# A change to a kernel

A Trainium2 kernel in raw Bass. Each change is traced through the code before it is run; then its result is given, and at the end why.

## The inputs

From the reference program:

~~~python
kernel_name = 'mk_conv_seq_d2_conv_nchw512_r4_034d18'
~~~

The reference program's inputs, by name, type and shape:

~~~text
x: float32 [32, 128, 32, 32]
L0_conv_W_theta: float32 [64, 128]
L0_conv_b_theta: float32 [64]
L0_conv_W_phi: float32 [64, 128]
L0_conv_b_phi: float32 [64]
L0_conv_W_fuse: float32 [128, 128]
L0_conv_b_fuse: float32 [128]
L1_conv_gn_w: float32 [128]
L1_conv_gn_b: float32 [128]
L1_conv_q_w: float32 [128, 128]
L1_conv_q_b: float32 [128]
L1_conv_k_w: float32 [128, 128]
L1_conv_k_b: float32 [128]
L1_conv_v_w: float32 [128, 128]
L1_conv_v_b: float32 [128]
L1_conv_p_w: float32 [128, 128]
L1_conv_p_b: float32 [128]
~~~

## The kernel

This version passes the check below. Parts that the changes do not touch are left out, as marked.

~~~python
from contextlib import ExitStack
from collections import namedtuple
from math import log
import concourse.bass as bass
from concourse import mybir
F32 = mybir.dt.float32
F32R = mybir.dt.float32r
F16 = mybir.dt.float16
ALU = mybir.AluOpType
ACT = mybir.ActivationFunctionType
AX = mybir.AxisListType
C = 128
D = 64
P = 128
HALF = 512
EPS = 1e-5
GROUPS = 32
SLOTS = 16
PHASE = 8
GROUP = 4
PV_LAG = 6
OUT_LAG = 10
Y_LAG = 2
TURNED = 3
COPIED = 0
LO_SLOTS = {0: 2, 4: 7, 8: 10, 12: 14}
PART = (0, 1, 0, 2, 1, 0, 1, 2) * 2
PARTS = 3
PAIRS = 3
E_SCALE = 32768.0
V_TOP = 16384.0
BOUND_MIN = 1e-20
NORM_MAX = 64.0
BOUNDS = {"pv": 1, "q": 2, "k": 3}
UNITS = {0: "gn1", 1: "gn2", 2: "v1", 4: "k0", 5: "k1", 6: "q0", 7: "q1", 8: "w0", 9: "w1", 10: "tp0", 12: "tp1",
         14: "mx", 15: "v0"}
STAGE = {"v1": 0, "k0": 1, "k1": 0, "q0": 1, "q1": 0, "w0": 1, "w1": 0, "v0": 1}
SPLIT_LAG = {"v1": 2, "k0": 1, "k1": 1, "q0": 1, "q1": 1, "w0": 1, "w1": 2, "v0": 1}
STAGES = 2
XR_SLOT = 0
XS_SLOT = 1
X_MAX_SLOT = 7
X_SLOT = 8
X_LO_SLOTS = (9, 11)
H_SLOT = 2
H_LO_SLOTS = (3, 4)
RES_SLOTS = (5, 12)
PHI_SLOTS = {11: "tp0", 13: "tp1"}
INS = ["x", "w_theta_t", "w_phi_t", "w_fuse_t", "q_w_t", "k_w_t", "p_w_t", "v_w", "vectors", "ident",
       "group_avg"]
B_TP, B_FUSE, B_Q, B_K, B_V, B_P, GN_W, GN_B = range(8)
It = namedtuple("It", "i like round")
def attention_pair(nc: bass.Bass, x, w_theta_t, w_phi_t, w_fuse_t, q_w_t, k_w_t, p_w_t, v_w, vectors,
                   ident_in, group_avg_in, y):
    NB, _, N = x.shape
    KB = N // P
    assert N == PHASE * P == 2 * HALF and NB >= 8
    def tile_at(g):
        i, s = divmod(g, SLOTS)
        return int(0 <= i < NB) if s < PHASE else int(1 <= i <= NB)
    def group_at(g):
        return int(g % GROUP == GROUP - 1 and tile_at(g))
    def crossed_at(g):
        return int(tile_at(g) and g % GROUP not in (TURNED, COPIED))
    def copied_at(g):
        return int(tile_at(g) and g % GROUP == COPIED)
    def turned_at(g):
        return int(tile_at(g) and g % GROUP == TURNED)
    def unit_at(g):
        i, s = divmod(g, SLOTS)
        name = UNITS.get(s)
        if name in ("tp0", "tp1", "v0", "mx"):
            return int(-1 <= i <= NB - 2)
        if name == "v1":
            return int(0 <= i < NB)
        return int(name is not None and 1 <= i <= NB)
    def kind_at(kinds):
        return lambda g: int(UNITS.get(g % SLOTS, "-")[0] in kinds and unit_at(g))
    tp_at, staged_at, mx_at = kind_at("t"), kind_at("qkvw"), kind_at("m")
    taken_at = kind_at("gtqkvw")
    def gn1_at(g):
        return int(UNITS.get(g % SLOTS) == "gn1" and unit_at(g))
    def h_at(g):
        i, s = divmod(g, SLOTS)
        return int(s == H_SLOT and 1 <= i <= NB)
    def x_at(g):
        i, s = divmod(g, SLOTS)
        return int(s == X_SLOT and -1 <= i <= NB - 2)
    def xr_at(g):
        i, s = divmod(g, SLOTS)
        return int(s == XR_SLOT and 0 <= i < NB)
    def out0_at(g):
        return int(group_at(g - OUT_LAG + 3) and (g - OUT_LAG) % SLOTS < PHASE)
    def out1_at(g):
        return int(group_at(g - OUT_LAG + 3) and (g - OUT_LAG) % SLOTS >= PHASE)
    def count(what, i, s):
        return sum(what(g) for g in range(-SLOTS, SLOTS * i + s))
    def value(at, it):
        now = at(it.like)
        if isinstance(it.i, int):
            return now
        return it.round * (at(it.like + 1) - now) + now
    def before(what, it, s):
        return value(lambda i: count(what, i, s), it)
    def here(what, it, s):
        return bool(what(SLOTS * it.like + s))
    def part(s):
        return PART[s % SLOTS]
    def part_before(i, s):
        g = SLOTS * i + s
        return next((p for p in range(g - 1, -1, -1) if tile_at(p) and part(p) == part(g)), None)
    def until_part_before(kind, it, s):
        return value(lambda i: count(kind, 0, (part_before(i, s) or 0) + 1), it)
    def same_pair(s):
        return lambda g: int(tile_at(g) and g % GROUP == s % GROUP)
    def same_group(s):
        return lambda g: int(group_at(g) and g // GROUP % 2 == s // GROUP % 2)
    def or_none(value):
        return max(value, 0) if isinstance(value, int) else value
    def et_free(it, s):
        return value(lambda i: count(group_at, i - 1, s - s % GROUP + GROUP), it)
    def iterations(eng, body, first):
        for i in range(first, 2):
            body(It(i, i, 0))
        with eng.Fori(0, NB - 3) as j:
            body(It(j + 2, 2, j))
        for i in range(NB - 1, NB + 2):
            body(It(i, i, 0))
    with ExitStack() as ctx:
        def sb(name, shape, dt=F32):
            return ctx.enter_context(nc.sbuf_tensor(name, shape, dt))
        def ps(name, shape):
            return ctx.enter_context(nc.psum_tensor(name, shape, F32))
        def sem(name):
            return ctx.enter_context(nc.semaphore(name))
# ... lines 136 to 138 left out
        vec_ready = sb("vec_ready", [C, 3])
# ... lines 140 to 155 left out
        h_hi, h_lo = sb("h_hi", [C, N], F16), sb("h_lo", [C, N], F16)
        theta2 = sb("theta2", [C, N], F32R)
        phi2 = sb("phi2", [C, 2, N], F32R)
        q_hi, q_lo = sb("q_hi", [C, N], F32R), sb("q_lo", [C, N], F32R)
        k_hi, k_lo = sb("k_hi", [C, N], F32R), sb("k_lo", [C, N], F32R)
        v_hi = [sb(f"v_hi{n}", [P, KB, C], F16) for n in range(2)]
        v_lo = [sb(f"v_lo{n}", [P, KB, C], F16) for n in range(2)]
        stage = sb("stage", [P, STAGES, HALF])
        e = sb("e", [P, N])
        e_copied = sb("e_copied", [P, N])
        neg_shifted, log_e = sb("neg_shifted", [P, 1]), sb("log_e", [P, 1])
        e_factors = sb("e_factors", [P, GROUP])
        pair = sb("pair", [P, PAIRS, 2, N], F16)
# ... lines 169 to 178 left out
        unscale = {n: sb(f"unscale_{n}", [P, 1]) for n in "qk"}
        rden_row = sb("rden_row", [P, 2, HALF])
        rden_dram = nc.dram_tensor("rden_dram", (2, P, GROUP), F32).ap()
# ... lines 182 to 186 left out
        m_ps = ps("m_ps", [C, HALF])
# ... lines 188 to 199 left out
        s_scores = sem("scores_ready")
# ... lines 201 to 205 left out
        s_copied_hi, s_copied = sem("copied_pair_hi_ready"), sem("copied_pair_ready")
        s_pair_t = [sem(f"pair_transposed{n}") for n in range(PAIRS)]
# ... lines 208 to 214 left out
        s_taken = sem("value_product_taken")
        s_x1 = sem("x1_ready")
        s_y = sem("y_ready")
        s_unit = sem("unit_ready")
        s_evac = sem("unit_taken_by_act")
        s_theta = sem("theta_hi_ready")
        s_tp = sem("theta_phi_ready")
        s_w_abs = sem("weights_abs_ready")
        s_gn_abs, s_h_bound, s_h_max = sem("gn_abs_ready"), sem("h_bound_ready"), sem("h_max_ready")
        s_h_part, s_h_scale, s_gn_scaled = sem("h_part_ready"), sem("h_scale_ready"), sem("gn_scaled_ready")
# ... lines 225 to 230 left out
        s_clamped = [sem(f"bound_clamped{n}") for n in range(4)]
        s_scale = [sem(f"value_scale_ready{n}") for n in range(4)]
        s_den = sem("den_scaled_ready")
        s_phi = sem("phi_twice")
        s_split_hi = sem("unit_split_hi")
        s_split = sem("unit_split")
        s_xhi = sem("x_hi_ready")
        s_xsplit = sem("x_split")
# ... lines 239 to 243 left out
        s_hhi = sem("h_hi_ready")
        s_h32 = sem("h_ready")
        s_carrier = sem("wait_carrier")
        s_h = sem("h_split")
        block = ctx.enter_context(nc.Block())
        LOADS0 = ((w_tp[:, 0:D], w_theta_t), (w_tp[:, D:C], w_phi_t), (vec[:, :], vectors), (w_f[:, :], w_fuse_t))
        LOADS = ((ident[:, :], ident_in), (p_t[:, :], p_w_t), (v_n[:, :], v_w), (w_q[:, :], q_w_t),
                 (w_k[:, :], k_w_t), (group_avg[:, :], group_avg_in))
        def bounds_ps(n):
            return s_ps[:, PARTS - 1, (n - 1) * C:n * C]
        SPLITS = (("tp", w_tp), ("f", w_f), ("q", w_q), ("k", w_k), ("pv", w_pv))
        @block.sync
        def _(sp):
# ... lines 257 to 261 left out
            def batch(t, b):
                return t[b] if isinstance(b, int) else t[bass.ds(b, 1)].rearrange("a c n -> c (a n)")
            def transposes(it, s):
                if here(crossed_at, it, s - 2):
                    move(it, s - 2, crossed_at, s_pair)
                for t in [t for t in LO_SLOTS if LO_SLOTS[t] == s - 1]:
                    move(it, t, copied_at, s_copied)
            def move(it, t, kind, ready):
                if not here(kind, it, t):
                    return
                r = t % GROUP
                sp.wait_ge(ready, before(kind, it, t) + 1)
                sp.sem_inc(s_carrier)
                sp.wait_ge(s_pv, et_free(it, t))
                sp.sem_inc(s_carrier)
                sp.dma_start_transpose(et[:, t // GROUP % 4, r, :, :],
                                       pair[:, r, :, :].rearrange("q a n -> q (a n)")).then_inc(s_pair_t[r], 16)
            def reciprocals_out(it, s):
                first = s - 6
                if not (first % GROUP == 0 and here(tile_at, it, first)):
                    return
                n, g = before(group_at, it, first), first // GROUP % 2
                sp.wait_ge(s_rden, n + 1)
                sp.sem_inc(s_carrier)
                sp.wait_ge(s_rden_row[g], 16 * before(same_group(first), it, first))
                sp.sem_inc(s_carrier)
                sp.dma_start(rden_dram[g], rden[:, g, :]).then_inc(s_rden_dram[g], 16)
            def reciprocals_in(it, s):
                first = s - 7
                if not (first % GROUP == 0 and here(tile_at, it, first)):
                    return
                n, g = before(group_at, it, first), first // GROUP % 2
                sp.wait_ge(s_rden_dram[g], 16 * before(same_group(first), it, first) + 16)
                sp.sem_inc(s_carrier)
                sp.wait_ge(s_taken, or_none(n - 1))
                sp.sem_inc(s_carrier)
                sp.dma_start(rden_row[:, g, :],
                             rden_dram[g].rearrange("q t -> (q t)").partition_broadcast(P)).then_inc(s_rden_row[g], 16)
            def image_loads(it, s):
                if s == XS_SLOT and here(x_at, it, X_SLOT) and it.like != -1:
                    sp.wait_ge(s_xsplit, 2 * before(x_at, it, 0))
                    sp.sem_inc(s_carrier)
                    sp.wait_ge(s_x_max, before(x_at, it, 0))
                    sp.sem_inc(s_carrier)
                    sp.wait_ge(s_xr, before(xr_at, it, XS_SLOT))
                    sp.sem_inc(s_carrier)
                    sp.dma_start(xs[:, :], batch(x, it.i + 1)).then_inc(s_xs, 16)
            def stores(it, s):
                out = s - Y_LAG - 1
                if not here(out1_at, it, out):
                    return
                half = (out - OUT_LAG + PHASE) // GROUP
                cols = slice(half * HALF, (half + 1) * HALF)
                sp.wait_ge(s_y, before(out1_at, it, out) + 1)
                sp.sem_inc(s_carrier)
                sp.dma_start(batch(y, it.i - 2)[:, cols], y_sb[:, cols]).then_inc(s_store[half], 16)
            def phi_copies(it, s):
                unit = next((u for u, name in UNITS.items() if name == PHI_SLOTS.get(s)), None)
                if unit is None or not here(tp_at, it, unit):
                    return
                half = int(UNITS[unit][-1])
                cols = slice(half * HALF, (half + 1) * HALF)
                sp.wait_ge(s_tp, before(tp_at, it, unit) + 1)
                sp.sem_inc(s_carrier)
                sp.dma_start(phi2[0:D, :, cols].bitcast(F32), phi2[D:C, :, cols].bitcast(F32)).then_inc(s_phi, 16)
            def body(it):
                for s in range(SLOTS):
                    reciprocals_in(it, s)
                    transposes(it, s)
                    reciprocals_out(it, s)
                    image_loads(it, s)
                    stores(it, s)
                    phi_copies(it, s)
            iterations(sp, body, first=-1)
            for half in range(2):
                sp.wait_ge(s_store[half], 16 * NB)
        @block.tensor
        def _(pe):
            pe.wait_ge(s_weights, 2)
            def product(out, terms, start=True, stop=True):
                for n, (lhs_t, rhs) in enumerate(terms):
                    mm = pe.matmul(out, lhs_t, rhs, start=start and n == 0, stop=stop and n == len(terms) - 1)
                return mm
            def scores(it, s, half):
                if not here(tile_at, it, s):
                    return
                if half == 0:
                    last = part_before(it.like, s)
                    if last is not None and copied_at(last):
                        pe.wait_ge(s_exp, until_part_before(tile_at, it, s))
                    if last is not None and crossed_at(last):
                        pe.wait_ge(s_pair, until_part_before(crossed_at, it, s))
                    if last is not None and turned_at(last):
                        pe.wait_ge(s_tlo, until_part_before(turned_at, it, s))
                    if s == 0:
                        pe.wait_ge(s_phi, 16 * before(tp_at, it, 0))
                    if s == PHASE:
                        pe.wait_ge(s_split, before(staged_at, it, 7))
                    if s == PHASE + GROUP:
                        pe.wait_ge(s_split, before(staged_at, it, 8))
                out = s_ps[:, part(s), half * HALF:(half + 1) * HALF]
                t = s % PHASE
                qs, ks = slice(t * P, (t + 1) * P), slice(half * HALF, (half + 1) * HALF)
# ... lines 365 to 369 left out
                if half == 1:
                    mm.then_inc(s_scores, 1)
            def transposes(it, s):
                t = s - 1
                if not here(turned_at, it, t):
                    return
                pe.wait_ge(s_exp, before(tile_at, it, t) + 1)
                for kb in range(KB):
                    mm = pe.transpose(s_ps[:, part(t), kb * P:(kb + 1) * P], e[:, kb * P:(kb + 1) * P], ident[:, :])
                mm.then_inc(s_tr, 1)
            def values(it, s):
                quarter = (s - PV_LAG) % GROUP
                first = s - PV_LAG - quarter
                if not here(tile_at, it, first):
                    return
                layer = int(first % SLOTS >= PHASE)
                if quarter == 0:
                    for r in range(PAIRS):
                        pe.wait_ge(s_pair_t[r], 16 * before(same_pair(r), it, first + GROUP))
                    pe.wait_ge(s_tlo, before(turned_at, it, first + GROUP))
                    if first % SLOTS == 0:
                        pe.wait_ge(s_split, before(staged_at, it, first + 3))
                    if first % SLOTS == PHASE:
                        pe.wait_ge(s_split, before(staged_at, it, first + 4))
                    pe.wait_ge(s_taken, before(group_at, it, first))
                g = first // GROUP % 4
                for kb in (2 * quarter, 2 * quarter + 1):
                    mm = product(o_ps[:, :], [(v_hi[layer][:, kb, :], et[:, g, :, kb, :]),
# ... lines 398 to 400 left out
                if quarter == 3:
                    mm.then_inc(s_pv, 1)
            def unit(it, s):
                if not here(unit_at, it, s):
                    return
                name = UNITS[s]
                pe.wait_ge(s_evac, before(taken_at, it, s))
                pe.wait_ge(s_tp, before(tp_at, it, s))
                pe.wait_ge(s_bound[0], before(mx_at, it, s))
                if name == "gn1":
                    pe.wait_ge(s_mv, before(gn1_at, it, s) + 1)
# ... lines 412 to 415 left out
                elif name == "mx":
                    pe.wait_ge(s_w_abs, 1)
                    pe.wait_ge(s_x_row, before(mx_at, it, s) + 1)
                    mm = pe.matmul(m_ps[:, 0:C], x_max_row[:, :], w_f_abs[:, :], start=True, stop=True)
                else:
                    half = int(name[-1])
                    if name[0] in "tv":
                        pe.wait_ge(s_xsplit, 2 * before(x_at, it, s) - 1 + half)
                        hi, lo, w = x_hi, x_lo, w_hl["tp" if name[0] == "t" else "f"]
                    else:
                        pe.wait_ge(s_h, 2 * before(h_at, it, s) - 1 + half)
                        hi, lo, w = h_hi, h_lo, w_hl[{"k": "k", "q": "q", "w": "pv"}[name[0]]]
                    if name[0] in "vw":
                        for b in range(GROUP):
                            px = slice((GROUP * half + b) * P, (GROUP * half + b + 1) * P)
                            mm = product(m_ps[:, b * C:(b + 1) * C], [(hi[:, px], w[:, 0, :]), (lo[:, px], w[:, 0, :]),
                                                                      (hi[:, px], w[:, 1, :])])
                    else:
                        px = slice(half * HALF, (half + 1) * HALF)
                        mm = product(m_ps[:, :], [(w[:, 0, :], hi[:, px]), (w[:, 0, :], lo[:, px]),
                                                  (w[:, 1, :], hi[:, px])])
                mm.then_inc(s_unit, 1)
            def body(it):
                for s in range(SLOTS):
                    scores(it, s, 0)
                    scores(it, s, 1)
                    unit(it, s)
                    transposes(it, s)
                    values(it, s)
# ... lines 445 to 459 left out
        def _(act):
# ... lines 461 to 467 left out
            def take_unit(it, s):
                if not here(taken_at, it, s):
                    return
                name = UNITS[s]
                act.wait_ge(s_unit, before(unit_at, it, s) + 1)
                if name == "gn1":
                    nc.scalar.activation(gmv[:, :], m_ps[:, 0:2], ACT.Copy).then_inc(s_evac, 1)
                    return
                if name == "gn2":
                    nc.scalar.activation(gvar[:, :], m_ps[:, 0:1], ACT.Identity,
                                         bias=gmv[:, 1:2]).then_inc(s_evac, 1)
                    return
                if name[0] == "t":
                    cols = slice(int(name[-1]) * HALF, (int(name[-1]) + 1) * HALF)
                    act.wait_ge(s_scores, before(tile_at, it, PHASE))
                    nc.scalar.activation(theta2[0:D, cols], m_ps[0:D, :], ACT.Identity,
                                         bias=vec_ready[0:D, 0:1]).then_inc(s_theta, 1)
                    nc.scalar.activation(phi2[D:C, 0, cols], m_ps[D:C, :], ACT.Identity,
                                         bias=vec_ready[D:C, 0:1]).then_inc(s_evac, 1)
                    return
                act.wait_ge(s_split, or_none(before(staged_at, it, s) + 1 - STAGES))
                to = stage[:, STAGE[name], :]
                if name[0] == "v":
                    act.wait_ge(s_scale[0], before(mx_at, it, s))
                    nc.scalar.activation(to, m_ps[:, :], ACT.Identity, scale=v_scale[0][:, 0:1]).then_inc(s_evac, 1)
                elif name[0] == "w":
                    nc.scalar.activation(to, m_ps[:, :], ACT.Copy, scale=1 / V_TOP).then_inc(s_evac, 1)
                else:
                    bias = vec_ready[:, 1:2] if name[0] == "q" else vec[:, B_K:B_K + 1]
                    nc.scalar.activation(to, m_ps[:, :], ACT.Identity, scale=unscale[name[0]][:, 0:1],
                                         bias=bias).then_inc(s_evac, 1)
            def inputs_hi(it, s):
                if here(h_at, it, s):
                    act.wait_ge(s_gn, before(h_at, it, s) + 1)
                    act.wait_ge(s_unit, before(unit_at, it, 0))
                    nc.scalar.activation(h_hi[:, :], x1[:, :], ACT.Identity, scale=gn_a[:, 0:1],
                                         bias=gn_b[:, 0:1]).then_inc(s_hhi, 1)
            def exponentials(it, s):
                t = s - 1
# ... lines 507 to 523 left out
            def turned_hi(it, s):
                t = s - 2
                if not here(turned_at, it, t):
                    return
                act.wait_ge(s_tr, before(turned_at, it, t) + 1)
                act.wait_ge(s_pv, et_free(it, t))
                nc.scalar.activation(et[:, t // GROUP % 4, TURNED, 0:KB, :],
                                     s_ps[:, part(t), :].rearrange("k (b q) -> k b q", b=KB), ACT.Copy,
                                     scale=E_SCALE).then_inc(s_thi, 1)
            def pair_hi(it, s):
                t = s - 1
                if not here(tile_at, it, t) or here(turned_at, it, t):
                    return
                n, r = before(tile_at, it, t), t % GROUP
                act.wait_ge(s_exp, n + 1)
                act.wait_ge(s_pair_t[r], 16 * before(same_pair(t), it, t))
                if here(copied_at, it, t):
                    nc.scalar.activation(pair[:, r, 0, :], e_copied[:, :], ACT.Copy).then_inc(s_copied_hi, 1)
                    return
                nc.scalar.activation(pair[:, r, 0, :], s_ps[:, part(t), :], ACT.Copy,
                                     scale=E_SCALE).then_inc(s_pair_hi, 1)
            def body(it):
                for s in range(SLOTS):
                    turned_hi(it, s)
                    exponentials(it, s)
                    pair_hi(it, s)
                    take_unit(it, s)
                    inputs_hi(it, s)
# ... lines 552 to 564 left out
        def _(dve):
            def split_weights(n):
                name, w = SPLITS[n]
                nc.vector.tensor_copy(w_hl[name][:, 0, :], w[:, :]).then_inc(s_whi, 1)
                dve.wait_ge(s_whi, n + 1)
                hi = w_hl[name][:, 0, :]
                nc.vector.tensor_tensor(w_hl[name][:, 1, :], w[:, :], hi if name in BOUNDS else hi.bitcast(F32),
                                        ALU.subtract).then_inc(s_weights, 1)
            def absolute(to, of, sem):
                nc.vector.scalar_tensor_tensor(out=to, in0=of, scalar=-1.0, in1=of, op0=ALU.mult,
                                               op1=ALU.max).then_inc(sem, 1)
            def largest_bound(layer, src):
                nc.vector.tensor_reduce(bound[layer][:, :], src, AX.X, ALU.max).then_inc(s_bound[layer], 1)
            def value_scale(layer, n):
                dve.wait_ge(s_bound[layer], n)
                nc.vector.tensor_scalar(clamped[layer][:, :], bound[layer][:, :], BOUND_MIN, 1 / V_TOP, ALU.max,
                                        ALU.mult).then_inc(s_clamped[layer], 1)
                dve.wait_ge(s_clamped[layer], n)
                dve.sem_inc(s_carrier)
                nc.vector.reciprocal(v_scale[layer][:, :], clamped[layer][:, :]).then_inc(s_scale[layer], 1)
# ... lines 585 to 603 left out
            def maxima(it, s):
                t = s - 1
                if not here(tile_at, it, t):
                    return
                dve.wait_ge(s_scores, before(tile_at, it, t) + 1)
                nc.vector.tensor_reduce(neg_max[:, t % 4:t % 4 + 1], s_ps[:, part(t), :], AX.X, ALU.max,
                                        negate=True).then_inc(s_max, 1)
            def take_lo(it, s):
                t = s - 2
                if not here(tile_at, it, t) or here(copied_at, it, t):
                    return
                r = t % GROUP
                if here(turned_at, it, t):
                    blocks = et[:, t // GROUP % 4, TURNED, :, :]
                    dve.wait_ge(s_thi, before(turned_at, it, t) + 1)
                    nc.vector.scalar_tensor_tensor(out=blocks[:, KB:2 * KB, :],
                                                   in0=s_ps[:, part(t), :].rearrange("k (b q) -> k b q", b=KB),
                                                   scalar=E_SCALE, in1=blocks[:, 0:KB, :],
                                                   op0=ALU.mult, op1=ALU.subtract).then_inc(s_tlo, 1)
                    return
                dve.wait_ge(s_pair_hi, before(crossed_at, it, t) + 1)
                nc.vector.scalar_tensor_tensor(out=pair[:, r, 1, :], in0=s_ps[:, part(t), :], scalar=E_SCALE,
                                               in1=pair[:, r, 0, :], op0=ALU.mult,
                                               op1=ALU.subtract).then_inc(s_pair, 1)
            def reciprocals(it, s):
                first = s - 6
                if not (first % GROUP == 0 and here(tile_at, it, first)):
                    return
                n, g = before(group_at, it, first), first // GROUP % 2
                layer = int(first % SLOTS >= PHASE)
                dve.wait_ge(s_exp, before(tile_at, it, first + GROUP))
                dve.wait_ge(s_scale[layer], 1 if layer else before(mx_at, it, first))
                nc.vector.scalar_tensor_tensor(out=den_scaled[:, :], in0=den[:, g, :], scalar=v_scale[layer][:, 0:1],
                                               in1=e_factors[:, :], op0=ALU.mult, op1=ALU.mult).then_inc(s_den, 1)
                dve.wait_ge(s_den, n + 1)
                dve.wait_ge(s_rden_dram[g], 16 * before(same_group(first), it, first))
                nc.vector.reciprocal(rden[:, g, :], den_scaled[:, :]).then_inc(s_rden, 1)
            def normalised(it, s):
                first = s - OUT_LAG
                half, g = first // GROUP % 2, first // GROUP % 2
                cols = slice(half * HALF, (half + 1) * HALF)
                if not (here(out0_at, it, s) or here(out1_at, it, s)):
                    return
                n = before(group_at, it, first)
                dve.wait_ge(s_pv, n + 1)
                dve.wait_ge(s_rden_row[g], 16 * before(same_group(first), it, first) + 16)
                if here(out0_at, it, s):
                    dve.wait_ge(s_h32, before(h_at, it, s))
                    dve.wait_ge(s_hhi, before(h_at, it, s))
                    dve.wait_ge(s_copy[half], before(h_at, it, s))
                else:
                    m = before(lambda g: out1_at(g) and (g - OUT_LAG) // GROUP % 2 == half, it, s)
                    dve.wait_ge(s_store[half], 16 * m)
                to = x1 if here(out0_at, it, s) else y_sb
                nc.vector.tensor_tensor(to[:, cols].rearrange("c (t q) -> c t q", t=GROUP),
                                        o_ps[:, :].rearrange("c (t q) -> c t q", t=GROUP),
                                        rden_row[:, g, :].rearrange("c (q t) -> c t q", t=GROUP),
                                        ALU.mult).then_inc(s_taken, 1)
            def statistics(it, s, half):
                if not (here(out0_at, it, s) and (s - OUT_LAG) // GROUP % 2 == half):
                    return
                n = before(out0_at, it, s)
                dve.wait_ge(s_x1, n + 1)
                nc.vector.bn_stats(stats[:, half, :], x1[:, half * HALF:(half + 1) * HALF]).then_inc(s_stats, 1)
                if half == 1:
                    dve.wait_ge(s_stats, n + 1)
                    dve.sem_inc(s_carrier)
                    nc.vector.bn_aggr(mean_var[:, :], stats[:, :, :].rearrange("p a b -> p (a b)")).then_inc(s_mv, 1)
            def x_maxima(it, s):
                if s != X_MAX_SLOT or not here(x_at, it, X_SLOT):
                    return
                n = before(x_at, it, s)
                dve.wait_ge(s_xs, 16 * (n + 1))
                dve.wait_ge(s_x_row, n)
                nc.vector.tensor_reduce(x_max[:, :], xs[:, :], AX.X, ALU.max,
                                        apply_absolute_value=True).then_inc(s_x_max, 1)
            def take_unit(it, s):
                s = s - 1
                if here(mx_at, it, s):
                    value_scale(0, before(mx_at, it, s) + 1)
                if here(tp_at, it, s):
                    cols = slice(int(UNITS[s][-1]) * HALF, (int(UNITS[s][-1]) + 1) * HALF)
                    dve.wait_ge(s_theta, before(tp_at, it, s) + 1)
                    nc.vector.scalar_tensor_tensor(out=theta2[D:C, cols], in0=m_ps[0:D, :],
                                                   scalar=vec_ready[0:D, 0:1], in1=theta2[0:D, cols].bitcast(F32),
                                                   op0=ALU.add, op1=ALU.subtract)
                    dve.wait_ge(s_evac, before(taken_at, it, s) + 1)
                    nc.vector.scalar_tensor_tensor(out=phi2[D:C, 1, cols], in0=m_ps[D:C, :],
                                                   scalar=vec_ready[D:C, 0:1], in1=phi2[D:C, 0, cols].bitcast(F32),
                                                   op0=ALU.add, op1=ALU.subtract).then_inc(s_tp, 1)
            def take_bounds(it, s):
                if here(mx_at, it, s - 1):
                    dve.wait_ge(s_unit, before(unit_at, it, s - 1) + 1)
                    largest_bound(0, m_ps[:, 0:C])
            def body(it):
                for s in range(SLOTS):
                    take_bounds(it, s)
                    maxima(it, s)
                    normalised(it, s)
                    take_lo(it, s)
                    take_unit(it, s)
                    reciprocals(it, s)
                    x_maxima(it, s)
                    statistics(it, s - 2, 0)
                    statistics(it, s - 1, 1)
            body(It(-1, -1, 0))
# ... lines 710 to 713 left out
            for m, (n, name, w) in enumerate(bounded):
                nc.vector.tensor_scalar(w[:, :], w[:, :], h_max[:, 0:1], 1.0, ALU.mult, ALU.mult).then_inc(s_rows, 1)
                dve.wait_ge(s_rows, m + 1)
                absolute(w_abs[name][:, :], w[:, :], s_w_abs)
# ... lines 718 to 732 left out
        def _(pool):
# ... lines 734 to 740 left out
            def scaled(*args):
                pool.sem_inc(s_carrier)
                return nc.gpsimd.tensor_scalar(*args)
            def rest(out, in_, hi, sem):
                nc.gpsimd.tensor_tensor(out, in_, hi, ALU.subtract).then_inc(sem, 1)
            def split_units(it, s):
                s = next((s - lag for lag in (1, 2) if SPLIT_LAG.get(UNITS.get((s - lag) % SLOTS)) == lag), None)
# ... lines 748 to 750 left out
                half, n = int(name[-1]), before(staged_at, it, s)
                src = stage[:, STAGE[name], :]
                pool.wait_ge(s_evac, before(taken_at, it, s) + 1)
                if name[0] in "qk":
                    pool.wait_ge(s_scores, before(tile_at, it, 0))
                    cols = slice(half * HALF, (half + 1) * HALF)
                    hi, lo = (t[:, cols] for t in ((q_hi, q_lo) if name[0] == "q" else (k_hi, k_lo)))
                    hi_read = hi.bitcast(F32)
                else:
                    layer = int(name[0] == "w")
                    used = 0 if layer else s - s % SLOTS + (PHASE if name == "v0" else -PHASE)
                    pool.wait_ge(s_pv, before(group_at, it, used))
                    blocks = slice(GROUP * half, GROUP * (half + 1))
                    hi, lo = (v[layer][:, blocks, :].rearrange("p b c -> p (b c)") for v in (v_hi, v_lo))
                    hi_read = hi
                scaled(hi, src, 1.0, 1.0, ALU.mult, ALU.mult).then_inc(s_split_hi, 1)
                pool.wait_ge(s_split_hi, n + 1)
                rest(lo, src, hi_read, s_split)
# ... lines 769 to 788 left out
            def inputs(it, s):
# ... lines 790 to 808 left out
                if s in X_LO_SLOTS and here(x_at, it, X_SLOT):
                    half = X_LO_SLOTS.index(s)
                    cols = slice(half * HALF, (half + 1) * HALF)
                    pool.wait_ge(s_xhi, before(x_at, it, s))
                    rest(x_lo[:, cols], xs[:, cols], x_hi[:, cols].bitcast(F32), s_xsplit)
            def copied_lo(it, s):
                for t in [t for t in LO_SLOTS if LO_SLOTS[t] == s]:
                    if here(copied_at, it, t):
                        pool.wait_ge(s_copied_hi, before(copied_at, it, t) + 1)
                        rest(pair[:, COPIED, 1, :], e_copied[:, :], pair[:, COPIED, 0, :], s_copied)
            def outputs(it, s):
                first = s - OUT_LAG
                half = first // GROUP % 2
                cols = slice(half * HALF, (half + 1) * HALF)
                if here(out0_at, it, s):
                    pool.wait_ge(s_taken, before(group_at, it, first) + 1)
                    pool.wait_ge(s_xr, before(xr_at, it, s))
                    nc.gpsimd.tensor_tensor(x1[:, cols], x1[:, cols], xr[:, cols], ALU.add).then_inc(s_x1, 1)
            def second_outputs(it, s):
                first = s - OUT_LAG
                half = first // GROUP % 2
                cols = slice(half * HALF, (half + 1) * HALF)
                if here(out1_at, it, s):
                    pool.wait_ge(s_taken, before(group_at, it, first) + 1)
                    m = before(lambda g: out1_at(g) and (g - OUT_LAG) // GROUP % 2 == half, it, s)
                    pool.wait_ge(s_copy[half], m + 1)
                    nc.gpsimd.tensor_tensor(y_sb[:, cols], y_sb[:, cols], x1_res[:, cols], ALU.add).then_inc(s_y, 1)
            def residuals(it, s):
                if here(xr_at, it, s):
                    pool.wait_ge(s_xs, 16 * before(x_at, it, s))
                    pool.wait_ge(s_x1, before(out0_at, it, s))
                    scaled(xr[:, :], xs[:, :], 1.0, vec[:, B_FUSE:B_FUSE + 1], ALU.mult, ALU.add).then_inc(s_xr, 1)
                if s in RES_SLOTS and here(h_at, it, H_SLOT):
                    half = RES_SLOTS.index(s)
                    cols = slice(half * HALF, (half + 1) * HALF)
                    pool.wait_ge(s_x1, before(out0_at, it, 0))
                    pool.wait_ge(s_y, before(out1_at, it, s))
                    scaled(x1_res[:, cols], x1[:, cols], 1.0, vec_ready[:, 2:3], ALU.mult,
                           ALU.add).then_inc(s_copy[half], 1)
            def body(it):
                for s in range(SLOTS):
                    group_norm(it, s)
                    outputs(it, s)
                    inputs(it, s)
                    split_units(it, s)
                    copied_lo(it, s)
                    second_outputs(it, s - Y_LAG)
                    residuals(it, s)
# ... lines 857 to 860 left out
def kernel(x, L0_conv_W_theta, L0_conv_b_theta, L0_conv_W_phi, L0_conv_b_phi, L0_conv_W_fuse, L0_conv_b_fuse,
# ... lines 862 to 883 left out
    args = [nc.dram_tensor(f"in_{n}", arrays[n].shape, F32, kind="ExternalInput").ap() for n in INS]
    out = nc.dram_tensor("out_y", (nb, c, hh * ww), F32, kind="ExternalOutput").ap()
# ... lines 886 to 889 left out
~~~

## The check

Each version is built for the chip and then run in the instruction-level simulator with its race detector on. The run must end, and the outputs must be finite and agree with the reference within bounds. A version can fail by a data race, a semaphore race, a deadlock, NaN or inf, wrong values, a read of memory that it has not written, or a refusal by the build. The simulator fills memory that was never written with NaN and refuses most reads of bytes that still belong to an earlier tile.

## Change 1, to the kernel above

~~~diff
--- before.py
+++ after.py
@@ -26,16 +26,16 @@
 LO_SLOTS = {0: 2, 4: 7, 8: 10, 12: 14}
 PART = (0, 1, 0, 2, 1, 0, 1, 2) * 2
 PARTS = 3
-PAIRS = 3
+PAIRS = 4
 E_SCALE = 32768.0
 V_TOP = 16384.0
 BOUND_MIN = 1e-20
 NORM_MAX = 64.0
 BOUNDS = {"pv": 1, "q": 2, "k": 3}
-UNITS = {0: "gn1", 1: "gn2", 2: "v1", 4: "k0", 5: "k1", 6: "q0", 7: "q1", 8: "w0", 9: "w1", 10: "tp0", 12: "tp1",
-         14: "mx", 15: "v0"}
-STAGE = {"v1": 0, "k0": 1, "k1": 0, "q0": 1, "q1": 0, "w0": 1, "w1": 0, "v0": 1}
-SPLIT_LAG = {"v1": 2, "k0": 1, "k1": 1, "q0": 1, "q1": 1, "w0": 1, "w1": 2, "v0": 1}
+UNITS = {0: "gn1", 1: "gn2", 2: "v1", 4: "k0", 5: "k1", 6: "q0", 7: "w0", 8: "q1", 9: "mx", 10: "tp0", 11: "w1",
+         12: "tp1", 14: "v0"}
+STAGE = {"v1": 0, "k0": 1, "k1": 0, "q0": 1, "w0": 0, "q1": 1, "tp0": 0, "w1": 1, "tp1": 0, "v0": 1}
+SPLIT_LAG = {"v1": 2, "k0": 1, "k1": 1, "q0": 1, "w0": 1, "q1": 1, "tp0": 1, "w1": 1, "tp1": 1, "v0": 1}
 STAGES = 2
 XR_SLOT = 0
 XS_SLOT = 1
@@ -45,7 +45,8 @@
 H_SLOT = 2
 H_LO_SLOTS = (3, 4)
 RES_SLOTS = (5, 12)
-PHI_SLOTS = {11: "tp0", 13: "tp1"}
+TP_COPY_SLOTS = {12: "tp0", 14: "tp1"}
+TP_COPIES = 4
 INS = ["x", "w_theta_t", "w_phi_t", "w_fuse_t", "q_w_t", "k_w_t", "p_w_t", "v_w", "vectors", "ident",
        "group_avg"]
 B_TP, B_FUSE, B_Q, B_K, B_V, B_P, GN_W, GN_B = range(8)
@@ -76,7 +77,7 @@
         return int(name is not None and 1 <= i <= NB)
     def kind_at(kinds):
         return lambda g: int(UNITS.get(g % SLOTS, "-")[0] in kinds and unit_at(g))
-    tp_at, staged_at, mx_at = kind_at("t"), kind_at("qkvw"), kind_at("m")
+    tp_at, staged_at, mx_at = kind_at("t"), kind_at("qkvwt"), kind_at("m")
     taken_at = kind_at("gtqkvw")
     def gn1_at(g):
         return int(UNITS.get(g % SLOTS) == "gn1" and unit_at(g))
@@ -111,8 +112,16 @@
         return next((p for p in range(g - 1, -1, -1) if tile_at(p) and part(p) == part(g)), None)
     def until_part_before(kind, it, s):
         return value(lambda i: count(kind, 0, (part_before(i, s) or 0) + 1), it)
+    def until_stage_before(it, s):
+        def last(i):
+            g = SLOTS * i + s
+            return next((p for p in range(g - 1, -SLOTS - 1, -1)
+                         if staged_at(p) and STAGE[UNITS[p % SLOTS]] == STAGE[UNITS[s]]), -SLOTS - 1)
+        return value(lambda i: count(staged_at, 0, last(i) + 1), it)
+    def place(s):
+        return PAIRS - 1 if s % GROUP == COPIED and s // GROUP % 2 else s % GROUP
     def same_pair(s):
-        return lambda g: int(tile_at(g) and g % GROUP == s % GROUP)
+        return lambda g: int(tile_at(g) and g % GROUP != TURNED and place(g) == place(s))
     def same_group(s):
         return lambda g: int(group_at(g) and g // GROUP % 2 == s // GROUP % 2)
     def or_none(value):
@@ -156,6 +165,7 @@
         h_hi, h_lo = sb("h_hi", [C, N], F16), sb("h_lo", [C, N], F16)
         theta2 = sb("theta2", [C, N], F32R)
         phi2 = sb("phi2", [C, 2, N], F32R)
+        tp_hl = [sb(f"tp_hl{n}", [C, 2, HALF], F32R) for n in range(2)]
         q_hi, q_lo = sb("q_hi", [C, N], F32R), sb("q_lo", [C, N], F32R)
         k_hi, k_lo = sb("k_hi", [C, N], F32R), sb("k_lo", [C, N], F32R)
         v_hi = [sb(f"v_hi{n}", [P, KB, C], F16) for n in range(2)]
@@ -217,8 +227,6 @@
         s_y = sem("y_ready")
         s_unit = sem("unit_ready")
         s_evac = sem("unit_taken_by_act")
-        s_theta = sem("theta_hi_ready")
-        s_tp = sem("theta_phi_ready")
         s_w_abs = sem("weights_abs_ready")
         s_gn_abs, s_h_bound, s_h_max = sem("gn_abs_ready"), sem("h_bound_ready"), sem("h_max_ready")
         s_h_part, s_h_scale, s_gn_scaled = sem("h_part_ready"), sem("h_scale_ready"), sem("gn_scaled_ready")
@@ -231,7 +239,7 @@
         s_clamped = [sem(f"bound_clamped{n}") for n in range(4)]
         s_scale = [sem(f"value_scale_ready{n}") for n in range(4)]
         s_den = sem("den_scaled_ready")
-        s_phi = sem("phi_twice")
+        s_tp_copy = [sem(f"theta_phi_copied{n}") for n in range(2)]
         s_split_hi = sem("unit_split_hi")
         s_split = sem("unit_split")
         s_xhi = sem("x_hi_ready")
@@ -275,7 +283,8 @@
                 sp.wait_ge(s_pv, et_free(it, t))
                 sp.sem_inc(s_carrier)
                 sp.dma_start_transpose(et[:, t // GROUP % 4, r, :, :],
-                                       pair[:, r, :, :].rearrange("q a n -> q (a n)")).then_inc(s_pair_t[r], 16)
+                                       pair[:, place(t), :, :].rearrange("q a n -> q (a n)")).then_inc(
+                                           s_pair_t[place(t)], 16)
             def reciprocals_out(it, s):
                 first = s - 6
                 if not (first % GROUP == 0 and here(tile_at, it, first)):
@@ -315,15 +324,21 @@
                 sp.wait_ge(s_y, before(out1_at, it, out) + 1)
                 sp.sem_inc(s_carrier)
                 sp.dma_start(batch(y, it.i - 2)[:, cols], y_sb[:, cols]).then_inc(s_store[half], 16)
-            def phi_copies(it, s):
-                unit = next((u for u, name in UNITS.items() if name == PHI_SLOTS.get(s)), None)
+            def tp_copies(it, s):
+                unit = next((u for u, name in UNITS.items() if name == TP_COPY_SLOTS.get(s)), None)
                 if unit is None or not here(tp_at, it, unit):
                     return
                 half = int(UNITS[unit][-1])
                 cols = slice(half * HALF, (half + 1) * HALF)
-                sp.wait_ge(s_tp, before(tp_at, it, unit) + 1)
+                sp.wait_ge(s_split, before(staged_at, it, unit) + 1)
                 sp.sem_inc(s_carrier)
-                sp.dma_start(phi2[0:D, :, cols].bitcast(F32), phi2[D:C, :, cols].bitcast(F32)).then_inc(s_phi, 16)
+                sp.wait_ge(s_scores, before(tile_at, it, PHASE))
+                sp.sem_inc(s_carrier)
+                theta_hl, phi_hl = (tp_hl[half][rows, :, :].bitcast(F32) for rows in (slice(0, D), slice(D, C)))
+                sp.dma_start(phi2[0:D, :, cols].bitcast(F32), phi_hl).then_inc(s_tp_copy[half], 16)
+                sp.dma_start(phi2[D:C, :, cols].bitcast(F32), phi_hl).then_inc(s_tp_copy[half], 16)
+                sp.dma_start(theta2[0:D, cols].bitcast(F32), theta_hl[:, 0, :]).then_inc(s_tp_copy[half], 16)
+                sp.dma_start(theta2[D:C, cols].bitcast(F32), theta_hl[:, 1, :]).then_inc(s_tp_copy[half], 16)
             def body(it):
                 for s in range(SLOTS):
                     reciprocals_in(it, s)
@@ -331,7 +346,7 @@
                     reciprocals_out(it, s)
                     image_loads(it, s)
                     stores(it, s)
-                    phi_copies(it, s)
+                    tp_copies(it, s)
             iterations(sp, body, first=-1)
             for half in range(2):
                 sp.wait_ge(s_store[half], 16 * NB)
@@ -354,11 +369,12 @@
                     if last is not None and turned_at(last):
                         pe.wait_ge(s_tlo, until_part_before(turned_at, it, s))
                     if s == 0:
-                        pe.wait_ge(s_phi, 16 * before(tp_at, it, 0))
+                        for n in range(2):
+                            pe.wait_ge(s_tp_copy[n], 16 * TP_COPIES * before(mx_at, it, 0))
                     if s == PHASE:
                         pe.wait_ge(s_split, before(staged_at, it, 7))
                     if s == PHASE + GROUP:
-                        pe.wait_ge(s_split, before(staged_at, it, 8))
+                        pe.wait_ge(s_split, before(staged_at, it, 9))
                 out = s_ps[:, part(s), half * HALF:(half + 1) * HALF]
                 t = s % PHASE
                 qs, ks = slice(t * P, (t + 1) * P), slice(half * HALF, (half + 1) * HALF)
@@ -384,14 +400,19 @@
                     return
                 layer = int(first % SLOTS >= PHASE)
                 if quarter == 0:
-                    for r in range(PAIRS):
-                        pe.wait_ge(s_pair_t[r], 16 * before(same_pair(r), it, first + GROUP))
+                    for t in range(first, first + TURNED):
+                        pe.wait_ge(s_pair_t[place(t)], 16 * before(same_pair(t), it, first + GROUP))
                     pe.wait_ge(s_tlo, before(turned_at, it, first + GROUP))
+                    if first % SLOTS == 0:
+                        pe.wait_ge(s_split, before(staged_at, it, first))
+                    if first % SLOTS == PHASE:
+                        pe.wait_ge(s_split, before(staged_at, it, first))
+                    pe.wait_ge(s_taken, before(group_at, it, first))
+                if quarter == 2:
                     if first % SLOTS == 0:
                         pe.wait_ge(s_split, before(staged_at, it, first + 3))
                     if first % SLOTS == PHASE:
                         pe.wait_ge(s_split, before(staged_at, it, first + 4))
-                    pe.wait_ge(s_taken, before(group_at, it, first))
                 g = first // GROUP % 4
                 for kb in (2 * quarter, 2 * quarter + 1):
                     mm = product(o_ps[:, :], [(v_hi[layer][:, kb, :], et[:, g, :, kb, :]),
@@ -405,7 +426,6 @@
                     return
                 name = UNITS[s]
                 pe.wait_ge(s_evac, before(taken_at, it, s))
-                pe.wait_ge(s_tp, before(tp_at, it, s))
                 pe.wait_ge(s_bound[0], before(mx_at, it, s))
                 if name == "gn1":
                     pe.wait_ge(s_mv, before(gn1_at, it, s) + 1)
@@ -420,20 +440,25 @@
                 else:
                     half = int(name[-1])
                     if name[0] in "tv":
-                        pe.wait_ge(s_xsplit, 2 * before(x_at, it, s) - 1 + half)
+                        hi_sem, hi_value = s_xhi, before(x_at, it, s)
+                        lo_sem, lo_value = s_xsplit, 2 * before(x_at, it, s) - 1 + half
                         hi, lo, w = x_hi, x_lo, w_hl["tp" if name[0] == "t" else "f"]
                     else:
-                        pe.wait_ge(s_h, 2 * before(h_at, it, s) - 1 + half)
+                        hi_sem, hi_value = s_hhi, before(h_at, it, s)
+                        lo_sem, lo_value = s_h, 2 * before(h_at, it, s) - 1 + half
                         hi, lo, w = h_hi, h_lo, w_hl[{"k": "k", "q": "q", "w": "pv"}[name[0]]]
+                    pe.wait_ge(hi_sem, hi_value)
                     if name[0] in "vw":
+                        pe.wait_ge(lo_sem, lo_value)
                         for b in range(GROUP):
                             px = slice((GROUP * half + b) * P, (GROUP * half + b + 1) * P)
                             mm = product(m_ps[:, b * C:(b + 1) * C], [(hi[:, px], w[:, 0, :]), (lo[:, px], w[:, 0, :]),
                                                                       (hi[:, px], w[:, 1, :])])
                     else:
                         px = slice(half * HALF, (half + 1) * HALF)
-                        mm = product(m_ps[:, :], [(w[:, 0, :], hi[:, px]), (w[:, 0, :], lo[:, px]),
-                                                  (w[:, 1, :], hi[:, px])])
+                        product(m_ps[:, :], [(w[:, 0, :], hi[:, px]), (w[:, 1, :], hi[:, px])], stop=False)
+                        pe.wait_ge(lo_sem, lo_value)
+                        mm = product(m_ps[:, :], [(w[:, 0, :], lo[:, px])], start=False)
                 mm.then_inc(s_unit, 1)
             def body(it):
                 for s in range(SLOTS):
@@ -477,19 +502,13 @@
                     nc.scalar.activation(gvar[:, :], m_ps[:, 0:1], ACT.Identity,
                                          bias=gmv[:, 1:2]).then_inc(s_evac, 1)
                     return
-                if name[0] == "t":
-                    cols = slice(int(name[-1]) * HALF, (int(name[-1]) + 1) * HALF)
-                    act.wait_ge(s_scores, before(tile_at, it, PHASE))
-                    nc.scalar.activation(theta2[0:D, cols], m_ps[0:D, :], ACT.Identity,
-                                         bias=vec_ready[0:D, 0:1]).then_inc(s_theta, 1)
-                    nc.scalar.activation(phi2[D:C, 0, cols], m_ps[D:C, :], ACT.Identity,
-                                         bias=vec_ready[D:C, 0:1]).then_inc(s_evac, 1)
-                    return
-                act.wait_ge(s_split, or_none(before(staged_at, it, s) + 1 - STAGES))
+                act.wait_ge(s_split, until_stage_before(it, s))
                 to = stage[:, STAGE[name], :]
                 if name[0] == "v":
                     act.wait_ge(s_scale[0], before(mx_at, it, s))
                     nc.scalar.activation(to, m_ps[:, :], ACT.Identity, scale=v_scale[0][:, 0:1]).then_inc(s_evac, 1)
+                elif name[0] == "t":
+                    nc.scalar.activation(to, m_ps[:, :], ACT.Identity, bias=vec_ready[:, 0:1]).then_inc(s_evac, 1)
                 elif name[0] == "w":
                     nc.scalar.activation(to, m_ps[:, :], ACT.Copy, scale=1 / V_TOP).then_inc(s_evac, 1)
                 else:
@@ -534,7 +553,7 @@
                 t = s - 1
                 if not here(tile_at, it, t) or here(turned_at, it, t):
                     return
-                n, r = before(tile_at, it, t), t % GROUP
+                n, r = before(tile_at, it, t), place(t)
                 act.wait_ge(s_exp, n + 1)
                 act.wait_ge(s_pair_t[r], 16 * before(same_pair(t), it, t))
                 if here(copied_at, it, t):
@@ -677,20 +696,10 @@
                 dve.wait_ge(s_x_row, n)
                 nc.vector.tensor_reduce(x_max[:, :], xs[:, :], AX.X, ALU.max,
                                         apply_absolute_value=True).then_inc(s_x_max, 1)
-            def take_unit(it, s):
+            def bound_to_scale(it, s):
                 s = s - 1
                 if here(mx_at, it, s):
                     value_scale(0, before(mx_at, it, s) + 1)
-                if here(tp_at, it, s):
-                    cols = slice(int(UNITS[s][-1]) * HALF, (int(UNITS[s][-1]) + 1) * HALF)
-                    dve.wait_ge(s_theta, before(tp_at, it, s) + 1)
-                    nc.vector.scalar_tensor_tensor(out=theta2[D:C, cols], in0=m_ps[0:D, :],
-                                                   scalar=vec_ready[0:D, 0:1], in1=theta2[0:D, cols].bitcast(F32),
-                                                   op0=ALU.add, op1=ALU.subtract)
-                    dve.wait_ge(s_evac, before(taken_at, it, s) + 1)
-                    nc.vector.scalar_tensor_tensor(out=phi2[D:C, 1, cols], in0=m_ps[D:C, :],
-                                                   scalar=vec_ready[D:C, 0:1], in1=phi2[D:C, 0, cols].bitcast(F32),
-                                                   op0=ALU.add, op1=ALU.subtract).then_inc(s_tp, 1)
             def take_bounds(it, s):
                 if here(mx_at, it, s - 1):
                     dve.wait_ge(s_unit, before(unit_at, it, s - 1) + 1)
@@ -701,7 +710,7 @@
                     maxima(it, s)
                     normalised(it, s)
                     take_lo(it, s)
-                    take_unit(it, s)
+                    bound_to_scale(it, s)
                     reciprocals(it, s)
                     x_maxima(it, s)
                     statistics(it, s - 2, 0)
@@ -751,7 +760,11 @@
                 half, n = int(name[-1]), before(staged_at, it, s)
                 src = stage[:, STAGE[name], :]
                 pool.wait_ge(s_evac, before(taken_at, it, s) + 1)
-                if name[0] in "qk":
+                if name[0] == "t":
+                    pool.wait_ge(s_tp_copy[half], 16 * TP_COPIES * or_none(before(mx_at, it, s) - 1))
+                    hi, lo = tp_hl[half][:, 0, :], tp_hl[half][:, 1, :]
+                    hi_read = hi.bitcast(F32)
+                elif name[0] in "qk":
                     pool.wait_ge(s_scores, before(tile_at, it, 0))
                     cols = slice(half * HALF, (half + 1) * HALF)
                     hi, lo = (t[:, cols] for t in ((q_hi, q_lo) if name[0] == "q" else (k_hi, k_lo)))
@@ -815,7 +828,7 @@
                 for t in [t for t in LO_SLOTS if LO_SLOTS[t] == s]:
                     if here(copied_at, it, t):
                         pool.wait_ge(s_copied_hi, before(copied_at, it, t) + 1)
-                        rest(pair[:, COPIED, 1, :], e_copied[:, :], pair[:, COPIED, 0, :], s_copied)
+                        rest(pair[:, place(t), 1, :], e_copied[:, :], pair[:, place(t), 0, :], s_copied)
             def outputs(it, s):
                 first = s - OUT_LAG
                 half = first // GROUP % 2
~~~

### Trace

**Step 1. The hunks in order.**
- Constants: `PAIRS` 3→4. `UNITS` has w0 at 7, q1 at 8, mx at 9, tp0 at 10, w1 at 11, tp1 at 12, v0 at 14. `STAGE` and `SPLIT_LAG` gain tp0 and tp1. `TP_COPY_SLOTS` is 12 and 14.
- `staged_at` includes "t". `until_stage_before` and `place` are new, and `same_pair` is built on `place`.
- SBUF gains `tp_hl`, two of [128, 2, 512] F32R. `s_theta`, `s_tp`, `s_phi` go; `s_tp_copy[2]` comes; `s_pair_t` grows to four.
- SP: `move` uses `place(t)`. `tp_copies` issues four DMAs into `phi2` and `theta2`.
- PE: `scores` waits on `s_tp_copy`, and on staged counts before slot 9 at s=12. `values` has split waits at quarters 0 and 2. `unit` drops `s_tp`, adds `hi_sem` and `lo_sem`, and reorders the terms.
- ACT: tp units go to `stage`; `pair_hi` uses `place`.
- DVE: the tp work is removed, and `bound_to_scale` keeps `value_scale(0, ...)`.
- Pool: `split_units` writes `tp_hl`; `copied_lo` uses `place`.

**Step 2. Stage buffers.** Does ACT overwrite a stage that Pool still reads? In iteration -1 the staged units are tp0 (stage 0), tp1 (0), v0 (1). For tp1, `until_stage_before` finds p=-6, counts from -16 through -6, and gives 1, so tp1 waits until tp0 is split. tp0 finds nothing and waits for 0. v1 of iteration 0 (stage 0) finds tp1 at -4 and waits for 2. Iteration 1 holds all ten units, so for i=2 and 3 the counts differ by ten and the linear form holds up to NB-2. Closed by `act.wait_ge(s_split, until_stage_before(it, s))`.

**Step 3. Split slots.** Do two units fall on one Pool slot? v1→4, k0→5, k1→6, q0→7, w0→8, q1→9, tp0→11, w1→12, tp1→13, v0→15. They are distinct and in staged order, so `s_split_hi` at n+1 names the right unit. Three lines of `split_units` are left out.

**Step 4. `tp_hl` and its copies.** Pool at tp0 waits for `64 * (before(mx_at, it, 10) - 1)`. Since mx is at 9, iteration -1 gives 0 and iteration 0 gives 64, which is the whole previous set of four DMAs. The next set cannot be issued before Pool has passed that wait, so no later increment can stand in for an earlier one. SP waits for `s_split` at tp0's count plus 1 and for `s_scores` through slot 7, the last reader of `theta2` and `phi2`. PE at slot 0 of iteration 0 waits for 64 on both semaphores. Rows 0:64 of `tp_hl` are theta and rows 64:128 phi, matching the columns of `w_tp`. `theta2` gets hi above lo and `phi2` gets both halves twice, as before. Shapes are [64, 2, 512] and [64, 512]. This place holds.

**Step 5. Pairs.** `place` gives 0, 1, 2 for tiles 0, 1, 2 and 3, 1, 2 for tiles 4, 5, 6. `take_lo` still writes `pair[:, r, 1, :]`, but only for r of 1 or 2, where `place` is equal. `values` with first=4 waits on places 3, 1, 2, each counted before slot 8. ACT rewrites place 0 at tile 8 after `16 * before(same_pair(t))`. Closed.

**Step 6. V blocks and scores.** For first=0, quarter 0 reads blocks 0 and 1, written by v0 of the previous iteration, and the count before slot 0 includes it. Quarter 2 reads blocks 4 and 5 and counts v1 through slot 2. For first=8, the count before 8 includes w0 at 7, and the one before 12 includes w1 at 11. Scores at 8 need k0, k1, q0, all below 7; scores at 12 need q1 at 8, and the count before 9 covers it. Pool's v0 split at 15 waits for `s_pv` through the groups of slots 0..7, and PE ends the last of them at slot 13. No cycle.

**Step 7. The product order.** hi·hi and the w-lo·hi term open the group with `start=True`, and the lo term follows with `start=False` into the same bank of `m_ps`. The intervening wait starts no other group there. The group is whole.

**Step 8. mx at slot 9.** PE writes `m_ps`, DVE's `take_bounds` at slot 10 reads it, and tp0 waits for `s_bound[0]`. The writer of `x_max_row` is in lines left out, so its slot is not judged.

**Step 9. Readers of `v_scale[0]`.** The move takes `value_scale(0, ...)` from DVE slot 15 to slot 10. Who still needs the old value then? `reciprocals` runs when `first = s - 6` is a multiple of four: slot 6 for first=0, slot 10 for first=4, both layer 0. Within one slot the body calls `bound_to_scale(it, s)` and then `reciprocals(it, s)`.

Iteration 0, slot 10: `before(mx_at, 9) + 1` is 2, so DVE issues `nc.vector.reciprocal(v_scale[0][:, :], clamped[0][:, :])`, which raises `s_scale[0]` to 2. Next, `reciprocals` waits for `s_exp` at 8 and for `s_scale[0]` at `before(mx_at, it, 4)`, which is 1. That value came from iteration -1. The multiply then reads `v_scale[0][:, 0:1]` as its scalar. Before the change the write came five slots later.

**Step 10. Does any wait order that read after the write?** `s_exp` at 8 comes from ACT's exponentials of tiles 0..7. The body of `exponentials` is left out, but a value computed after mx of this iteration is not what those tiles need, and no printed line ties `s_exp` at 8 to `s_scale[0]` at 2. The threshold 1 is already met before the write issues. Only DVE program order remains. The Trainium skill's VectorE page says the pipeline drain does not make a same-engine read after write safe, and names a [P,1] statistic used as the next op's scalar as read stale. The kernel follows that elsewhere: `dve.wait_ge(s_clamped[layer], n)` and `dve.wait_ge(s_den, n + 1)` sit between dependent DVE operations. Here no such wait exists.

**Step 11. And the value?** Even if the write lands first, group 4..7 of image 0 is divided by image 1's scale, while its V was staged with image 0's. The result would be finite and off by the ratio of the two bounds. A middle trip i=5 does the same: the write raises `s_scale[0]` to 7 and the read waits for 6. In iteration NB-1 mx is absent, so the last image is spared.

**Step 12. Remaining growth.** `pair` adds 4 KiB and `tp_hl` 8 KiB per partition; the total cannot be formed from the printed lines. Semaphores: three go and three come.

**Step 13. Weighing.** The unordered write and read of `v_scale[0]` on DVE at iteration 0, slot 10 is present on every schedule and is met during the run. Wrong values for second groups would show only in the final comparison and may be small. A late `x_max_row` remains unseen. The forecast is a data race on `v_scale[0]`, with wrong values as the second possibility if the detector accepts queue order.

Verdict before the run: it fails with a data race (chance of passing: 5 in 100).

### Result

The version failed with a data race.

~~~text
RaceCondition: Single-core race (core 0)
READ(v_scale0) without proper synchronization with prior op WRITE(v_scale0) which is DVE instruction #62, but this READ is only synchronized with DVE instructions through #61.
Prior Instruction I-3155 : DVE Reciprocal out=[dt.float32@v_scale0_set:[[1, 128], [1, 1]]] in=[dt.float32@clamped0_set:[[1, 128], [1, 1]]]  update:S[value_scale_ready0]++1
Current Instruction I-3158 : DVE TensorScalarPtr wait:S[value_scale_ready0]>=1 out=[dt.float32@den_scaled_set:[[4, 128], [1, 4]]] in=[dt.float32@den_set+4:[[8, 128], [1, 4]], dt.float32@v_scale0_set:[[1, 128], [1, 1]], dt.float32@e_factors_set:[[4, 128], [1, 4]]] op0=AluOpType.mult reverse0=False op1=AluOpType.mult reverse1=False apply_transpose=False is_tensor_scalar_addr=False is_scalar_tensor_tensor=True is_tensor_tensor_scan=False negate_second_output=False  update:S[den_scaled_ready]++1
~~~

## Trying a fix

Steps 9 to 11 found this: I-3155, the reciprocal in `bound_to_scale`, is DVE #62; I-3158, the `den_scaled` multiply, is ordered only through #61. With mx at 9, slot 10 needs the old scale. Reading before writing restores both value and order; a wait alone would not.

~~~diff
--- before.py
+++ after.py
@@ -711,6 +711,6 @@
                     normalised(it, s)
                     take_lo(it, s)
+                    reciprocals(it, s)
                     bound_to_scale(it, s)
-                    reciprocals(it, s)
                     x_maxima(it, s)
                     statistics(it, s - 2, 0)
~~~

At slot 10 the multiply now reads the current image's scale, and `dve.wait_ge(s_den, n + 1)` orders that read before the write. The ACT read for v1 ends before mx starts, through `s_evac`; v0 at 14 still gets the new scale. No count or space changes. DVE reaches the write later, yet only v0 needs it, so no cycle appears. Left-out waits and faults in later iterations remain the risk, but the printed chains hold. Chance of passing: 85 in 100.

The patched version passed the check.

The pass confirms that `reciprocals(it, s)` before `bound_to_scale(it, s)` cures the race; the values agree too, though the patched version was not run on a chip. It adds no wait and keeps mx at 9; it gives up only the earlier call within slot 10. The forecast's "only v0 needs it" is false: v1 at slot 2 and layer 0's `reciprocals` at slots 6 and 10 of the next iteration read that scale too.

## Why change 1 failed

A single-buffered value may be replaced only after its last reader, and a wait for a count that earlier increments already meet does not order the read after a write whose increment it does not count. The Trainium skill's VectorE page says the drain does not make a same-engine read after write safe. Before the change the write came at slot 15, after slot 10's read and its `s_den` wait.

On a chip (not run) the order is equally open: a landed write gives the wrong scale, while a stale read would happen to give the right one.

The trace in hindsight. The forecast of a data race was right, and step 9 decided it. Step 10 put aside `s_exp` although `exponentials` is left out, which was partly a guess; the message settles it. Step 11's wrong scale follows from the code, but no run shows it separately; it did not add that a stale read would return the intended value. Step 8's doubt about the writer of `x_max_row` and step 3's about the left-out lines of `split_units` caused no failure in the patched version. The same pass supports steps 2 and 4 to 7 in the simulator.

To carry over. When a change moves a write that replaces a single-buffered value, list every reader of the old value, compare slots and call order within a shared slot, and check that each of these reads is ordered before the overwrite. Check also that each reader of the new value is ordered after that write by a wait that covers it or an explicit drain, even on one engine.
